# A change to a kernel

A Trainium2 kernel in raw Bass. Each change is traced through the code before it is run; then its result is given, and at the end why.

## The inputs

From the reference program:

~~~python
kernel_name = 'mk_prb_d1_jaxref_r4_f2e13b'
~~~

The reference program's inputs, by name, type and shape:

~~~text
L0_attn_x: float32 [16, 512, 256]
L0_attn_w_qkv: float32 [768, 256]
L0_attn_w_out: float32 [256, 256]
L0_ffn_wqkv: float32 [2, 256, 1536]
L0_ffn_q_scale: float32 [2, 64]
L0_ffn_k_scale: float32 [2, 64]
L0_ffn_wo: float32 [2, 512, 256]
L0_ffn_ln_g: float32 [2, 256]
L0_ffn_ln_b: float32 [2, 256]
L0_ffn_w1: float32 [2, 256, 1364]
L0_ffn_b1: float32 [2, 1364]
L0_ffn_w2: float32 [2, 682, 256]
L0_ffn_b2: float32 [2, 256]
~~~

## The kernel

This version passes the check below. Parts that the changes do not touch are left out, as marked.

~~~python
from contextlib import ExitStack
import numpy as np
import concourse.bass as bass
from concourse import mybir
ALU = mybir.AluOpType
ACT = mybir.ActivationFunctionType
AX = mybir.AxisListType
F32, F16, BF16, I32 = mybir.dt.float32, mybir.dt.float16, mybir.dt.bfloat16, mybir.dt.int32
P = 128
WSCALE = 1024.0
KBOOST = 32.0
EPS = 1e-5
# ... lines 13 to 18 left out
    def up(self, I, n=1):
        self.seen[I.id] = self.seen.get(I.id, 0) + n
        return self.sem, n
    def at(self, I, n):
        return self.sem, I.b * self.per + (n + 1)
# ... lines 24 to 30 left out
class Section:
    def __init__(self, name, steps, loop=None):
        self.name, self.steps, self.loop = name, steps, loop
class PsumPlan:
    def __init__(self, pools, sections, tiles_of, outer, slow):
# ... lines 36 to 38 left out
        for sec in sections:
# ... lines 40 to 42 left out
            last_step = {(step[1].id, key): n for n, step in enumerate(sec.steps["PE"]) for key, _, _ in tiles_of(step)}
            f0, e0 = dict(fills), dict(frees)
            for n, step in enumerate(sec.steps["PE"]):
# ... lines 46 to 59 left out
            rounds = sec.loop[1] - sec.loop[0] if sec.loop else 1
            self.per_loop[sec.name] = {s: (fills[s] - f0[s], frees[s] - e0[s]) for s in slots}
            for s in slots:
                fills[s] = f0[s] + rounds * (fills[s] - f0[s])
                frees[s] = e0[s] + rounds * (frees[s] - e0[s])
        self.per_outer = {s: (fills[s], frees[s]) for s in slots}
ENGINES = ("PE", "ACT", "DVE", "POOL", "SP")
def woven(order, **streams):
    found = {}
    for engine in ENGINES:
        found[engine] = []
        for word in (order if isinstance(order, str) else order[engine]).split():
            stream, step = word.split(".")
            kind, *r = step.split(",")
            if stream in streams:
                found[engine].append((kind, streams[stream], *[int(v) for v in r]))
    return found
def joined(*parts):
    return {engine: [step for part in parts for step in part[engine]] for engine in ENGINES}
# ... lines 79 to 109 left out
class Walk:
    def __init__(self, phase, eng, name, batches_per_outer=0):
        self.ph, self.eng, self.name, self.bpo = phase, eng, name, batches_per_outer
    def run(self, steps, layer=None):
        for sec in self.ph.sections:
            if sec.loop:
                with self.eng.Fori(sec.loop[0], sec.loop[1]) as i:
# ... lines 117 to 131 left out
    def _count(self, s, base, which):
        v = base
        if self.sec.loop:
            v = v + (self.i - self.sec.loop[0]) * self.ph.plan.per_loop[self.sec.name][s][which]
# ... lines 136 to 141 left out
    def is_free(self, *key):
        s, _, frees, _ = self.ph.plan.tile[(self.sec.name, self.I.id) + key]
        return At((self.ph.free[s], self._count(s, frees, 1) + 1), frees)
    def is_drained(self, *key):
        s, _, frees, n_free = self.ph.plan.tile[(self.sec.name, self.I.id) + key]
        return At((self.ph.free[s], self._count(s, frees + n_free, 1) + 1), frees + n_free)
    def wait(self, a, b):
        if a[0] is b[0]:
            self.eng.wait_ge(*max(a, b, key=lambda at: at.count))
        else:
            self.eng.wait_ge(*a)
            self.eng.wait_ge(*b)
# ... lines 154 to 166 left out
def rope_tables(T, Dh):
    half = Dh // 2
    inv = (np.float32(1.0) / np.float32(10000.0) ** (np.arange(half, dtype=np.float32) / np.float32(half))).astype(np.float32)
    ang = (np.arange(T, dtype=np.float32)[None, :] * inv[:, None]).astype(np.float64)
    freq = (np.arange(P) // (P // 2 // half)) % half
# ... lines 172 to 197 left out
def full_attention_phase(nc, counts, x, w_qkv, w_out, out, attn_res):
    B, T, D = x.shape
    NT, NC = T // P, D // P
    H = 16
    DH = D // H
# ... lines 203 to 209 left out
    S = P // 2
# ... lines 211 to 213 left out
    last = B - 1
    order = {
        "PE": """T.M2,3,0,0 B.M1,0,0 B.M1,0,1 T.M2,3,0,1 T.M2,3,1,0 T.M2,3,1,1 T.MV,3,0,0 T.MV,3,0,1 B.M1,1,0 T.MV,3,1,0 T.MV,3,1,1
               T.M2,3,2,0 B.M1,1,1 B.M1,2,0 T.M2,3,2,1 B.M1,2,1 T.MV,3,2,0 T.MV,3,2,1 T.M2,3,3,0 T.M2,3,3,1 B.M1,3,0 T.MV,3,3,0
               B.M1,3,1 B.M1,4,0 A.XT B.M1,4,1 B.MM,0 T.MV,3,3,1 T.MO,3 B.M1,5,0 B.M1,5,1 A.PQ,0 T.MT A.PQ,1 B.M1,6,0 T.MP B.M2,0,0,0
               B.M2,0,0,1 B.M1,6,1 B.MV,0,0,0 B.MV,0,0,1 B.M2,0,1,0 B.M1,7,0 B.M2,0,1,1 B.M1,7,1 B.M2,0,2,0 B.M2,0,2,1 B.MV,0,1,0
               B.MV,0,1,1 B.M1,8,0 B.M2,0,3,0 B.M1,8,1 B.MM,1 B.M1,9,0 A.PV B.M1,9,1 B.M2,0,3,1 B.MV,0,2,0 B.MV,0,2,1 B.M1,10,0
# ... lines 221 to 225 left out
        "ACT": """T.M2,3,0,0 T.M2,3,0,1 T.M2,3,1,0 T.M2,3,1,1 T.MV,3,0,0 T.MV,3,0,1 T.MV,3,1,0 T.MV,3,1,1 T.M2,3,2,0 T.M2,3,2,1
               T.MV,3,2,0 T.MV,3,2,1 T.M2,3,3,0 T.M2,3,3,1 A.XT B.MM,0 T.MV,3,3,0 T.MV,3,3,1 T.MT A.SP,0 B.M2,0,0,0 B.M2,0,0,1
               B.MV,0,0,0 B.MV,0,0,1 B.M2,0,1,0 B.M2,0,1,1 B.M2,0,2,0 B.M2,0,2,1 B.MV,0,1,0 B.MV,0,1,1 B.M2,0,3,0 B.MM,1 A.PV
               B.M2,0,3,1 B.MV,0,2,0 B.MV,0,2,1 B.M2,1,0,0 A.SP,1 B.M2,1,0,1 B.MV,0,3,0 B.MV,0,3,1 B.M2,1,1,0 B.M2,1,1,1 B.MV,1,0,0
# ... lines 230 to 232 left out
        "DVE": """B.M1,0,0 B.M1,0,1 A.LN,0 B.M1,1,0 B.M1,1,1 B.M1,2,0 B.M1,2,1 A.LN,2 B.M1,3,0 B.M1,3,1 B.M1,4,0 A.XT B.M1,4,1 B.M1,5,0
               T.MO,3 B.M1,5,1 A.PQ,0 T.MT A.PQ,1 B.M1,6,0 T.MP B.M1,6,1 B.M1,7,0 B.M1,7,1 B.M1,8,0 B.M1,8,1 B.M1,9,0 B.M1,9,1
               B.M1,10,0 B.M1,10,1 B.M1,11,0 B.M1,11,1 B.MO,0 B.M1,12,0 B.M1,12,1 B.M1,13,0 B.M1,13,1 B.M1,14,0 B.M1,14,1 B.M1,15,0
               B.M1,15,1 B.MO,1 B.MO,2""",
        "POOL": """A.LN,1 A.PQ,0 A.PQ,1 A.SP,0 A.SP,1""",
        "SP": """A.LX T.XR A.LS B.MM,0 A.ST,0 A.ST,1 B.MM,1 A.ST,2 T.MP A.ST,3 A.ST,4 B.MM,2 A.ST,5 A.ST,6 A.ST,7 B.MM,3""",
    }
    def a(name, par, add, first=False):
        return Inst(name, par, add, first)
    sections = [
        Section("start", woven(order, A=a("A_0", 0, lambda i: 0, True))),
        Section("first", joined(woven(order, B=a("B_0", 0, lambda i: 0), A=a("A_1", 1, lambda i: 1)),
                                woven(order, B=a("B_1", 1, lambda i: 1), T=a("T_0", 0, lambda i: 0), A=a("A_2", 0, lambda i: 2)))),
        Section("pairs", joined(woven(order, B=a("B_even", 0, lambda i: i * 2), T=a("T_odd", 1, lambda i: i * 2 - 1),
                                      A=a("A_odd", 1, lambda i: i * 2 + 1)),
                                woven(order, B=a("B_odd", 1, lambda i: i * 2 + 1), T=a("T_even", 0, lambda i: i * 2),
                                      A=a("A_even", 0, lambda i: i * 2 + 2))), loop=(1, B // 2 - 1)),
        Section("end", joined(woven(order, B=a("B_14", 0, lambda i: last - 1), T=a("T_13", 1, lambda i: last - 2),
                                    A=a("A_15", 1, lambda i: last)),
                              woven(order, B=a("B_15", 1, lambda i: last), T=a("T_14", 0, lambda i: last - 1)),
                              woven(order, T=a("T_15", 1, lambda i: last)))),
    ]
    pools = {"pair": ["p0", "p1", "p2"], "acc": ["o0", "o1"]}
    def tiles_of(step):
        kind, I, *r = step
        return {
            "XT": lambda: [(("XT",), "pair", 1)],
            "PQ": lambda: [(("PQ", *r), "pair", 1)],
            "PV": lambda: [(("PV",), "pair", 1)],
# ... lines 262 to 269 left out
    with ExitStack() as ctx:
# ... lines 271 to 275 left out
        wq_h, wq_l = sb("wq_h", [P, NC, 3 * D], F16), sb("wq_l", [P, NC, 3 * D], F16)
        wo_h, wo_l = sb("wo_h", [P, NC, D], F16), sb("wo_l", [P, NC, D], F16)
        cos_t, sin_t = sb("cos", [P, T], F32), sb("sin", [P, 2, T], F32)
        ident, identf = sb("ident", [P, P], F16), sb("identf", [P, P], F32)
        xin, xr = sb("xin", [P, NT, D], F32), sb("xr", [P, NT, D], F32)
        res, xn = sb("res", [P, NT, D], F32), sb("xn", [P, NT, D], F32)
# ... lines 282 to 291 left out
        OT = [sb(f"OT{r}", [P, T], F32) for r in range(2)]
        rden, on = sb("rden", [P, NT * HG], F32), sb("on", [P, NT, D], F32)
        oT_h, oT_l = sb("oT_h", [P, NC, T], F16), sb("oT_l", [P, NC, T], F16)
        mark_r = sb("mark_r", [1, 1], F32)
        mark_v = sb("mark_v", [1, 1], F32)
        stage_q = QT[1][:, :, :].rearrange("p h t -> p (h t)").bitcast(F32)[:, 0:NC * 3 * D].rearrange("p (c n) -> p c n", c=NC)
        stage_o = QT[1][:, :, :].rearrange("p h t -> p (h t)").bitcast(F32)[:, NC * 3 * D:NC * 4 * D].rearrange("p (c n) -> p c n", c=NC)
# ... lines 299 to 318 left out
        def _(pe):
            w = Walk(ph, pe, "PE")
# ... lines 321 to 324 left out
            def xt(I):
                pe.wait_ge(*xn_ready.at(I, NT))
                pe.wait_ge(*w.is_free("XT"))
                for c in range(NC):
                    for t in range(NT):
                        mm = pe.transpose(psum[w.slot("XT")][:, c * T + t * P:c * T + (t + 1) * P],
                                          xn[:, t, c * P:(c + 1) * P], identf[:])
                mm.then_inc(*w.fills("XT"))
            def pq(I, i):
                w.wait(w.is_drained("XT"), w.is_free("PQ", i))
                for half in range(2):
                    n0 = i * D + half * P
                    for c in range(NC):
                        for k, (a_, b_) in enumerate(((wq_h, xT_h), (wq_l, xT_h), (wq_h, xT_l))):
                            mm = pe.matmul(psum[w.slot("PQ", i)][:, half * T:(half + 1) * T], a_[:, c, n0:n0 + P], b_[:, c, :],
                                           start=(c == 0 and k == 0), stop=(c == NC - 1 and k == 2))
                mm.then_inc(*w.fills("PQ", i))
            def pv(I):
                pe.wait_ge(*w.is_free("PV"))
                for t in range(NT):
                    for c in range(NC):
                        for k, (a_, b_) in enumerate(((xT_h, wq_h), (xT_h, wq_l), (xT_l, wq_h))):
                            mm = pe.matmul(psum[w.slot("PV")][:, t * D:(t + 1) * D], a_[:, c, t * P:(t + 1) * P],
                                           b_[:, c, 2 * D:3 * D], start=(c == 0 and k == 0), stop=(c == NC - 1 and k == 2))
                mm.then_inc(*w.fills("PV"))
            def m1(I, h, u):
                if h == u == 0:
                    pe.wait_ge(*stacked.at(I, stacked.per))
                pe.wait_ge(*w.is_free("M1", h, u))
                pr, t = h // 2, 2 * (h % 2) + u
                for e in range(2):
                    mm = pe.matmul(psum[w.slot("M1", h, u)][:, e * T:(e + 1) * T],
                                   QT[I.par][e * S:e * S + KR, pr, t * P:(t + 1) * P], KT[I.par][e * S:e * S + KR, pr, :],
                                   start=True, stop=True)
                mm.then_inc(*w.fills("M1", h, u))
            def mmax(I, g):
                w.wait(w.is_drained("M1", (g + 1) * HG - 1, NT // 2 - 1), w.is_free("MM", g))
# ... lines 362 to 365 left out
            def m2(I, g, kt, u):
                if kt == u == 0:
                    pe.wait_ge(*mrow_done.at(I, 32 * (g + 1)))
                pe.wait_ge(*w.is_free("M2", g, kt, u))
                pr = g * HG // 2 + u
                for e in range(2):
                    rows = slice(e * S, e * S + KR + 1)
# ... lines 373 to 375 left out
            def mv_(I, g, kt, u):
                if kt == u == 0:
                    pe.wait_ge(*w.is_free("MV", g))
                pe.wait_ge(*w.is_drained("M2", g, kt, u))
# ... lines 380 to 386 left out
            def mo(I, g):
                w.wait(w.is_drained("MV", g), w.is_free("MO", g))
                for t in range(NT):
                    mm = pe.transpose(psum[w.slot("MO", g)][:, t * P:(t + 1) * P], OT[g % 2][:, t * P:(t + 1) * P], identf[:])
                mm.then_inc(*w.fills("MO", g))
            def mt(I):
                w.wait(w.is_drained("MO", NG - 1), w.is_free("MT"))
# ... lines 394 to 398 left out
            def mp(I):
                w.wait(w.is_drained("MT"), w.is_free("MP"))
                for t in range(NT):
                    for c in range(NC):
                        for k, (a_, b_) in enumerate(((oT_h, wo_h), (oT_h, wo_l), (oT_l, wo_h))):
                            mm = pe.matmul(psum[w.slot("MP")][:, t * D:(t + 1) * D], a_[:, c, t * P:(t + 1) * P],
                                           b_[:, c, :], start=(c == 0 and k == 0), stop=(c == NC - 1 and k == 2))
                mm.then_inc(*w.fills("MP"))
            w.run({"XT": xt, "PQ": pq, "PV": pv, "M1": m1, "MM": mmax, "M2": m2, "MV": mv_, "MO": mo, "MT": mt, "MP": mp})
        @block.scalar
        def _(act):
            w = Walk(ph, act, "ACT")
            act.wait_ge(w_loaded, 16)
            act.activation(wq_h[:, :, 0:D], stage_q[:, :, 0:D], ACT.Copy, scale=WSCALE * DH ** -0.5).then_inc(w_hi, 1)
            act.activation(wq_h[:, :, D:3 * D], stage_q[:, :, D:3 * D], ACT.Copy, scale=WSCALE).then_inc(w_hi, 1)
# ... lines 414 to 417 left out
            def xt(I):
                act.wait_ge(*w.is_full("XT"))
                act.activation(xT_h[:].rearrange("p c t -> p (c t)"), psum[w.slot("XT")][:, :], ACT.Copy)\
                    .then_inc(*xT_h_ready.up(I))
            def pv(I):
                if I.id not in ("A_0", "A_1"):
                    act.wait_ge(*rden_late.before(I, 2))
                act.wait_ge(*w.is_full("PV"))
                act.activation(vm[I.par][:, :, :, 0:DH], psum[w.slot("PV")][:, :].rearrange("p (t h d) -> p t h d", t=NT, h=H),
                               ACT.Copy, scale=1 / WSCALE).then_inc(*w.frees("PV"))
# ... lines 428 to 447 left out
            def mv_(I, g, kt, u):
# ... lines 449 to 451 left out
                act.activation(OT[g % 2][:], psum[w.slot("MV", g)][:, :], ACT.Copy)\
# ... lines 453 to 457 left out
            w.run({"XT": xt, "PV": pv, "SP": sp_, "MM": mmax, "M2": m2, "MV": mv_, "MT": mt})
        @block.vector
        def _(dve):
            w = Walk(ph, dve, "DVE")
            dve.wait_ge(w_hi, 1)
            dve.scalar_tensor_tensor(wq_l[:, :, 0:D], stage_q[:, :, 0:D], WSCALE * DH ** -0.5, wq_h[:, :, 0:D],
                                     ALU.mult, ALU.subtract).then_inc(w_lo, 1)
            dve.wait_ge(w_hi, 2)
            dve.scalar_tensor_tensor(wq_l[:, :, D:3 * D], stage_q[:, :, D:3 * D], WSCALE, wq_h[:, :, D:3 * D],
# ... lines 467 to 470 left out
            for m in KT:
                for e in range(2):
                    dve.memset(m[e * S + S // 2:(e + 1) * S, :, :], 1.0).then_inc(const_done, 1)
# ... lines 474 to 481 left out
            def ln_statistics(I, link):
# ... lines 483 to 486 left out
                dve.memset(mark_v[:], 0.0)
# ... lines 488 to 497 left out
            def xt(I):
                dve.wait_ge(*xT_h_ready.at(I, 1))
                dve.tensor_tensor(xT_l[:].rearrange("p c t -> p (c t)"), psum[w.slot("XT")][:, :],
                                  xT_h[:].rearrange("p c t -> p (c t)"), ALU.subtract)\
                    .then_inc(*w.frees("XT"))
# ... lines 503 to 537 left out
            w.run({"LN": ln, "XT": xt, "PQ": pq, "M1": m1, "MO": mo, "MT": mt, "MP": mp})
        @block.gpsimd
        def _(pool):
# ... lines 541 to 563 left out
            def pq(I, i):
                pool.wait_ge(*w.is_drained("PQ", i))
# ... lines 566 to 569 left out
            w.run({"LN": ln, "PQ": pq, "SP": sp_})
        @block.sync
        def _(sp):
            hold = lambda at: stop(sp, at, sp_held)
            w = Walk(ph, sp, "SP")
# ... lines 575 to 581 left out
            def stack(I, k):
                i, pair = divmod(k, 4)
                dst, order_ = ((QT, (hi, lo, hi)), (KT, (hi, hi, lo)))[i]
                e, half = divmod(pair, 2)
# ... lines 586 to 588 left out
                for part, src in enumerate(order_):
                    r0 = e * S + part * DH + half * HB
                    sp.dma_start(dst[I.par][r0:r0 + HB, :, :], src[i][e * S:(e + 1) * S, half, :]).then_inc(*stacked.up(I, 16))
# ... lines 592 to 601 left out
            def mmax(I, g):
                hold(w.is_drained("MM", g))
                for e in range(2):
                    sp.dma_start(QT[I.par][e * S + KR:e * S + KR + 1, g * HG // 2:(g + 1) * HG // 2, :],
                                 mT[e * HG // 2:(e + 1) * HG // 2, :]).then_inc(*mrow_done.up(I, 16))
            def mp(I):
                hold(w.is_drained("MP"))
                sp.dma_start(res_v[I.b], res[:]).then_inc(*res_stored.up(I, 16))
            w.run({"LX": lx, "XR": xr_, "LS": ls, "ST": stack, "MM": mmax, "MP": mp})
            end = Inst("after", 0, None)
            end.b = B
            hold(xn_stored.at(end, 0))
            hold(res_stored.at(end, 0))
    return ph.measured()
def layers_phase(nc, counts, wqkv, q_scale, k_scale, wo, ln_g, ln_b, w1, b1, w2, b2, out, attn_res):
    B, T, D = out.shape
    L = wqkv.shape[0]
    NT, NC = T // P, D // P
    W = P
    INNER = wo.shape[1]
    H = 8
    DH = INNER // H
    NP_ = H // 2
    HID = w2.shape[1]
    NF = -(-HID // P)
    TAIL = HID - (NF - 1) * P
    NK = 2 * (NT - 1) * W + W
    G32 = 32
    HALF = P // 2
    base_cos, base_sin = xpos_tables(T, DH, W, 8.0)
    cos_d = nc.inline_tensor(base_cos, name="xpos_cos").ap()
    sin_d = nc.inline_tensor(base_sin, name="xpos_sin").ap()
    last_only = np.zeros((L, 1), np.float32)
# ... lines 635 to 652 stand in the diff
    sections = [
# ... lines 654 to 664 stand in the diff
    def tiles_of(step):
        kind, I, *r = step
        return {
            "WB": lambda: [(("WB",), "pair", 1)],
            "XT": lambda: [(("XT",), "pair", 1)],
            "QK": lambda: [(("QK", *r), "pair", 1)],
            "V": lambda: [(("V", *r), "pair", 1)],
            "ST": lambda: [(("STa", *r), "pair", 1), (("STb", *r), "pair", 1)],
            "L1": lambda: [(("L1", 2 * r[0] + e), "pair", 1) for e in range(2)],
            "LM": lambda: [(("LM",), "pair", 1)],
            "L2": lambda: [(("L2", 2 * r[0] + e), "pair", 1) for e in range(2)],
            "PV": lambda: [(("PV", *r), "pair", 1)],
            "OT": lambda: [(("OT", *r), "pair", 1)],
            "WO": lambda: [(("WO",), "pair", 1 if r[0] == 0 else None)],
            "XH": lambda: [(("XH",), "pair", 1)],
            "W1": lambda: [(("W1", *r), "pair", 1)],
            "W2": lambda: [(("W2",), "pair", 1 if r[0] == 0 else None)],
        }.get(kind, lambda: [])()
    with ExitStack() as ctx:
        def sb(name, shape, dt):
            return ctx.enter_context(nc.sbuf_tensor("f_" + name, shape, dt))
        ph = Phase(nc, ctx, "f", counts, pools, sections, tiles_of, outer=L, slow={"QK": 2.5})
        psum = {s: ctx.enter_context(nc.psum_tensor("f_" + s, [P, 1024], F32)) for s in pools["pair"]}
        wq_h, wq_l = sb("wq_h", [P, NC, 3 * INNER], F16), sb("wq_l", [P, NC, 3 * INNER], F16)
        wo_h, wo_l = sb("wo_h", [P, NP_, D], F16), sb("wo_l", [P, NP_, D], F16)
        w1_h, w1_l = sb("w1_h", [P, NC, 2 * HID], F16), sb("w1_l", [P, NC, 2 * HID], F16)
        wt_h, wt_l = [sb(n, [P, NC, HALF + TAIL], F16) for n in ("wt_h", "wt_l")]
        w2_h, w2_l = sb("w2_h", [P, NF, D], F16), sb("w2_l", [P, NF, D], F16)
        cos_t, sin_t = sb("cos", [P, NT, 2, DH], F32), sb("sin", [P, NT, 2, DH], F32)
        qk_scale, lng, lnb = sb("qk_scale", [P, 2, DH], F32), sb("lng", [P, NC], F32), sb("lnb", [P, NC], F32)
        b1_t, bias, b2_t = sb("b1", [P, 2, NF], F32), sb("bias", [P, 2, NF], F32), sb("b2", [P, D], F32)
# ... lines 696 to 698 left out
        xs = sb("xs", [P, NT, D], F32)
# ... lines 700 to 710 left out
        Pall = sb("Ph", [P, 4, 2, NK], F16)
        Pp = [Pall[:, r] for r in range(4)]
        rden, on = sb("rden", [P, NP_, 2, NT], F32), sb("on", [P, NT, INNER], F32)
        oT_h, oT_l = sb("oT_h", [P, NP_, T], F16), sb("oT_l", [P, NP_, T], F16)
        x1, x1s, xb = sb("x1", [P, NT, D], F32), sb("x1s", [P, NT, D // 2], F32), sb("xb", [P, NT, D], F32)
        stats, mv = sb("stats", [P, NT, 2, 6], F32), sb("mv", [P, NT, 2], F32)
        var, rstd, tmp = sb("var", [P, NT], F32), sb("rstd", [P, NT], F32), sb("tmp", [P, NT], F32)
        xh = sb("xh", [P, NT, D], F32)
        xhT_h, xhT_l = sb("xhT_h", [P, NC, T], F16), sb("xhT_l", [P, NC, T], F16)
        G, hp_ = [[sb(f"{n}{r}", [P, T], F32) for r in range(k)] for n, k in (("G", 2), ("hp", 3))]
        hT_h, hT_l = sb("hT_h", [P, NF, T], F16), sb("hT_l", [P, NF, T], F16)
        ar, xr = xh, sb("xr", [P, NT, D], F32)
        mark_v, mark_p = sb("mark_v", [1, 1], F32), sb("mark_p", [1, 1], F32)
        mark_l = sb("mark_l", [1, H], F32)
        mark_x, mark_h = sb("mark_x", [1, 1], F32), sb("mark_h", [1, 1], F32)
        st_q = qkt[:].rearrange("p h t -> p (h t)").bitcast(F32)[:, 0:NC * 3 * INNER].rearrange("p (c n) -> p c n", c=NC)
        st_1 = Pall[:].rearrange("p r e k -> p (r e k)").bitcast(F32)[:, 0:NC * 2 * HID].rearrange("p (c n) -> p c n", c=NC)
        st_2 = hT_h[:].rearrange("p f t -> p (f t)").bitcast(F32).rearrange("p (f n) -> p f n", f=NF)
        st_o = u[0][:].rearrange("p (f n) -> p f n", f=NP_)
        S = ph.new_signal
        wq_loaded, w1_loaded, wo_loaded, tables_loaded = S("wq_loaded"), S("w1_loaded"), S("wo_loaded"), S("tables_loaded")
        w_hi, w_lo, w1_scaled, tables_done = S("w_hi"), S("w_lo"), S("w1_scaled"), S("tables_done")
        x_loaded, xT_h_ready, sq_ready, rn_link = S("x_loaded"), S("xT_h_ready"), S("sq_ready"), S("rn_link")
        bt_used, u_ready, hi_ready, ss_ready, stack_ready = S("bt_used"), S("u_ready"), S("hi_ready"), S("ss_ready"), S("stack_ready")
        rden_ready, oT_h_ready = S("rden_ready"), S("oT_h_ready")
        negm_ready = S("negm_ready")
        rn_ready = S("rn_ready")
        x1_ready, shifted, ar_loaded, xb_ready, z_ready = S("x1_ready"), S("shifted"), S("ar_loaded"), S("xb_ready"), S("z_ready")
        ln_link, xh_ready, xhT_h_ready = S("ln_link"), S("xh_ready"), S("xhT_h_ready")
# ... lines 740 to 745 stand in the diff
        N_CONST, N_MASK = 7, 12
        out_v = out.rearrange("b (t p) d -> b p t d", p=P)
        res_v = attn_res.rearrange("b (t p) d -> b p t d", p=P)
        block = ctx.enter_context(nc.Block())
        def q_hi(r):
            return qst[r][:].rearrange("p h (s d) -> p (h s) d", s=2).rearrange("p (c x) d -> p c x d", x=4)[:, :, 0::3, :]
        def q_lo(r):
            return qst[r][:].rearrange("p h (s d) -> p (h s) d", s=2).rearrange("p (c x) d -> p c x d", x=4)[:, :, 1:3, :]
        def layer_inst(layer):
            I = Inst("layer", 0, None)
            I.b = layer
            return I
        def rows(f):
            return P if f < NF - 1 else TAIL
        def hidden(g, f):
            return slice(g * HID + f * P, g * HID + f * P + rows(f))
        @block.tensor
        def _(pe):
            w = Walk(ph, pe, "PE", B)
            pe.wait_ge(const_done, N_CONST)
            pe.wait_ge(mask_done, N_MASK)
            def weight_bias(I):
                K = layer_inst(w.layer)
                pe.wait_ge(*w1_loaded.at(K, w1_loaded.per))
                pe.wait_ge(*w.is_free("WB"))
                for g in range(2):
                    for f in range(NF):
                        for c in range(NC):
                            mm = pe.matmul(psum[w.slot("WB")][0:rows(f), g * NF + f:g * NF + f + 1],
# ... lines 775 to 778 left out
            def to_columns(key, src, ready):
                pe.wait_ge(*ready)
                pe.wait_ge(*w.is_free(key))
# ... lines 782 to 786 left out
            def xt(I):
                to_columns("XT", xs, x_loaded.at(I, 16))
            def qk(I, t):
                pe.wait_ge(*xT_ready.at(I, 1))
                pe.wait_ge(*w.is_free("QK", t))
                project("QK", t, (0, INNER))
# ... lines 793 to 800 left out
            def v_(I, t):
                pe.wait_ge(*xT_ready.at(I, 1))
                pe.wait_ge(*w.is_free("V", t))
                project("V", t, (2 * INNER,))
            def st(I, t):
                for key, ready, parts in (("STa", q_lo_ready, (qst, khh)), ("STb", stack_ready, (klt,))):
                    pe.wait_ge(*ready.at(I, t + 1))
                    pe.wait_ge(*w.is_free(key, t))
# ... lines 809 to 814 left out
            def l1(I, hp):
                w.wait(w.is_drained("STa", NT - 1), w.is_free("L1", 2 * hp))
                pe.wait_ge(*w.is_free("L1", 2 * hp + 1))
                tiles = [psum[w.slot("L1", 2 * hp + e)] for e in range(2)]
# ... lines 819 to 823 left out
                for n in range(NT):
                    lo = 1 if n == 0 else 0
                    for e, ps in enumerate(tiles):
                        half = slice(e * HALF, (e + 1) * HALF)
                        mm = pe.matmul(ps[:, (2 * n + lo) * W:2 * (n + 1) * W], QT[half, 2 * hp + e, n * W:(n + 1) * W],
                                       KH[half, 2 * hp + e, (n - 1 + lo) * W:(n + 1) * W], start=False, stop=True, skip_group_check=True)
                        if n == NT - 1:
                            mm.then_inc(*w.fills("L1", 2 * hp + e))
            def lm(I):
                pe.wait_ge(*negm_ready.at(I, 1))
                pe.wait_ge(*w.is_free("LM"))
                ps = psum[w.slot("LM")][:, :].bitcast(BF16)
                for t in range(NT):
                    mm = pe.transpose(ps[:, t * P:(t + 1) * P], negm4[:, t].rearrange("p g h -> p (g h)"), identb[:])
                mm.then_inc(*w.fills("LM"))
            def l2(I, hp):
                w.wait(w.is_drained("LM"), w.is_free("L2", 2 * hp))
                pe.wait_ge(*w.is_free("L2", 2 * hp + 1))
                def dst(e, j):
                    return psum[w.slot("L2", 2 * hp + e)][:, 2 * j * W:2 * j * W + min(2 * W, T - j * W)]
                def q(j):
                    return slice(j * W, j * W + min(2 * W, T - j * W))
                for j0 in range(2):
                    for e in range(2):
                        for j in (j0, j0 + 2):
                            g = slice((2 * e + j // 2) * G32, (2 * e + j // 2 + 1) * G32)
                            pe.matmul(dst(e, j), sel[g, 2 * hp + e, :], mT[g, q(j)], start=(j0 == 0), stop=False, skip_group_check=True)
                for e in range(2):
                    h = 2 * hp + e
                    for j in range(NT):
                        pe.matmul(dst(e, j), KH[:, h, j * W:(j + 1) * W], QT[:, h, q(j)], start=False, stop=False, skip_group_check=True)
                for j in range(NT):
                    for e in range(2):
                        half = slice(e * HALF, (e + 1) * HALF)
                        mm = pe.matmul(dst(e, j), KL[half, hp, j * W:(j + 1) * W], QT[half, 2 * hp + e, q(j)], start=False, stop=True,
                                       skip_group_check=True)
                        if j == NT - 1:
                            mm.then_inc(*w.fills("L2", 2 * hp + e))
            def pv(I, hp):
                pe.wait_ge(*p_lo_ready.at(I, 2 * hp + 2))
                pe.wait_ge(*w.is_free("PV", hp))
                for e in range(2):
                    h = 2 * hp + e
                    for t in range(NT):
                        for j in range(max(t - 1, 0), t + 1):
                            at = 2 * j + t - j
                            dst = psum[w.slot("PV", hp)][:, e * T + t * (DH + 1):e * T + (t + 1) * (DH + 1)]
                            p_hi, p_lo = [Pp[h % 4][:, part, at * W:(at + 1) * W] for part in range(2)]
                            pe.matmul(dst, p_hi, vl[:, j, h, 0:DH + 1], start=(t == 0), stop=False, skip_group_check=True)
                            pe.matmul(dst[:, 0:DH], p_hi, vl[:, j, h, DH + 1:], start=False, stop=False, skip_group_check=True)
# ... lines 874 to 880 stand in the diff
                                          on[:, t, c * P:(c + 1) * P], identf[:])
                mm.then_inc(*w.fills("OT", half))
            def to_rows(key, tiles, cs, n_k, parts, w_h, w_l):
                for t in tiles:
                    for c in cs:
                        for k, (a_, b_) in enumerate(((parts[0], w_h), (parts[0], w_l), (parts[1], w_h))):
                            mm = pe.matmul(psum[w.slot(key)][:, t * D:(t + 1) * D], a_[:, c, t * P:(t + 1) * P], b_[:, c, :],
                                           start=(c == 0 and k == 0 and t % 2 == 0), stop=(c == n_k - 1 and k == 2),
                                           skip_group_check=True)
                return mm
            def wo_(I, c):
                pe.wait_ge(*w.is_drained("OT", c // 2))
                if c == 0:
                    pe.wait_ge(*w.is_free("WO"))
                mm = to_rows("WO", range(NT), (c,), NP_, (oT_h, oT_l), wo_h, wo_l)
                if c == NP_ - 1:
                    mm.then_inc(*w.fills("WO"))
            def xh_(I):
                to_columns("XH", xh, xh_ready.at(I, 1))
            def w1_(I, f):
                pe.wait_ge(*xhT_ready.at(I, 1))
                pe.wait_ge(*w.is_free("W1", f))
                if f == NF - 1:
                    for c in range(NC):
                        for k, (a_, b_) in enumerate(((wt_h, xhT_h), (wt_l, xhT_h), (wt_h, xhT_l))):
                            mm = pe.matmul(psum[w.slot("W1", f)][0:HALF + TAIL, 0:T], a_[:, c, :], b_[:, c, :],
                                           start=(c == 0 and k == 0), stop=(c == NC - 1 and k == 2))
                    mm.then_inc(*w.fills("W1", f))
                    return
                for g in range(2):
                    for c in range(NC):
                        for k, (a_, b_) in enumerate(((w1_h, xhT_h), (w1_l, xhT_h), (w1_h, xhT_l))):
                            mm = pe.matmul(psum[w.slot("W1", f)][0:rows(f), g * T:(g + 1) * T], a_[:, c, hidden(g, f)], b_[:, c, :],
                                           start=(c == 0 and k == 0), stop=(c == NC - 1 and k == 2))
                mm.then_inc(*w.fills("W1", f))
            def w2_(I, part):
                if part == 0:
                    pe.wait_ge(*w.is_free("W2"))
                pe.wait_ge(*hl_ready.at(I, NF * (part + 1) // 3))
                mm = to_rows("W2", range(NT), range(NF * part // 3, NF * (part + 1) // 3), NF, (hT_h, hT_l), w2_h, w2_l)
                if part == 2:
                    mm.then_inc(*w.fills("W2"))
            with pe.Fori(0, L) as layer:
                w.run({"WB": weight_bias, "XT": xt, "QK": qk, "V": v_, "ST": st, "L1": l1, "LM": lm, "L2": l2, "PV": pv,
                       "OT": ot, "WO": wo_, "XH": xh_, "W1": w1_, "W2": w2_}, layer)
        @block.scalar
        def _(act):
# ... lines 928 to 943 left out
            def xt(I):
                act.wait_ge(*v_hi_ready.before(I, 1))
                act.wait_ge(*w.is_full("XT"))
                act.activation(xT_h[:, :, 1:T + 1], psum[w.slot("XT")][:, :].rearrange("p (c t) -> p c t", c=NC), ACT.Copy)\
                    .then_inc(*xT_h_ready.up(I))
            def qk(I, t):
                act.wait_ge(*w.is_full("QK", t))
                if t > 0:
                    act.wait_ge(*ss_ready.at(I, t))
                act.activation(sq[:], psum[w.slot("QK", t)][:, :], ACT.Square).then_inc(*sq_ready.up(I))
            def v_(I, t):
                act.wait_ge(*w.is_full("V", t))
                act.activation(vl[:, t, :, 0:DH], psum[w.slot("V", t)][:, 0:INNER].rearrange("p (h d) -> p h d", h=H), ACT.Copy,
# ... lines 957 to 972 left out
            def lm(I):
                act.wait_ge(*w.is_full("LM"))
                act.activation(mT[:], psum[w.slot("LM")][:, :].bitcast(BF16)[:, 0:T], ACT.Copy).then_inc(*w.frees("LM"))
            def l2(I, hp):
                for h in (2 * hp, 2 * hp + 1):
                    act.wait_ge(*w.is_full("L2", h))
                    if h >= 2:
                        act.wait_ge(*p_lo_ready.at(I, h - 1))
                    act.activation(Pl[h % 2][:], psum[w.slot("L2", h)][:, 0:NK], ACT.Exp, scale=1 / KBOOST)\
                        .then_inc(*w.frees("L2", h))
            def p_hi(I, hp):
                if hp >= 2:
                    act.wait_ge(*w.is_full("PV", hp - 2))
                for h in (2 * hp, 2 * hp + 1):
                    act.wait_ge(*masked.at(I, 2 * h + 2))
                    act.activation(Pp[h % 4][:, 0, :], Pl[h % 2][:], ACT.Copy).then_inc(*p_hi_ready.up(I))
            def ot(I, half):
                act.wait_ge(*w.is_full("OT", half))
                act.activation(oT_h[:, 2 * half:2 * half + 2, :].rearrange("p c t -> p (c t)"), psum[w.slot("OT", half)][:, :], ACT.Copy)\
                    .then_inc(*oT_h_ready.up(I))
            def xh_(I):
                act.wait_ge(*w.is_full("XH"))
                act.activation(xhT_h[:].rearrange("p c t -> p (c t)"), psum[w.slot("XH")][:, :], ACT.Copy).then_inc(*xhT_h_ready.up(I))
            def w1_(I, f):
                n = rows(f)
                act.wait_ge(*w.is_full("W1", f))
                gates = psum[w.slot("W1", f)][0:n, T:2 * T] if f < NF - 1 else psum[w.slot("W1", f)][0:n, 0:T]
                act.activation(G[f % 2][0:n, :], gates, ACT.Gelu, bias=bias[0:n, 1, f:f + 1],
                               scale=1 / WSCALE).then_inc(*g_ready.up(I))
            def h1(I, f):
                n = rows(f)
                act.wait_ge(*w.is_drained("W1", f))
# ... lines 1005 to 1007 left out
            with act.Fori(0, L) as layer:
                w.run({"WB": weight_hi, "XT": xt, "QK": qk, "V": v_, "HI": hi, "ST": st, "LM": lm, "L2": l2, "PH": p_hi, "OT": ot,
                       "XH": xh_, "W1": w1_, "H1": h1}, layer)
        @block.vector
        def _(dve):
            w = Walk(ph, dve, "DVE", B)
# ... lines 1014 to 1023 left out
            dve.memset(mark_v[:], 0.0).then_inc(const_done, 1)
            dve.wait_ge(const_done, N_CONST - 2)
            dve.memset(mark_v[:], 0.0).then_inc(const_done, 2)
# ... lines 1027 to 1062 left out
            def xt(I):
                dve.wait_ge(*xT_h_ready.at(I, 1))
                dve.tensor_tensor(xT_l[:, :, 1:T + 1], psum[w.slot("XT")][:, :].rearrange("p (c t) -> p c t", c=NC),
                                  xT_h[:, :, 1:T + 1], ALU.subtract).then_inc(*w.frees("XT"))
                dve.memset(mark_x[:], 0.0).then_inc(*xT_ready.up(I))
            def qk(I, t):
                ps = psum[w.slot("QK", t)]
# ... lines 1070 to 1084 left out
                ins.then_inc(*w.frees("QK", t))
            def v_(I, t):
                dve.wait_ge(*v_hi_ready.at(I, t + 1))
                dve.scalar_tensor_tensor(vl[:, t, :, DH + 1:], psum[w.slot("V", t)][:, 0:INNER].rearrange("p (h d) -> p h d", h=H),
                                         1 / WSCALE, vl[:, t, :, 0:DH], ALU.mult, ALU.subtract).then_inc(*w.frees("V", t))
            def p_lo(I, hp):
                for h in (2 * hp, 2 * hp + 1):
                    dve.wait_ge(*p_hi_ready.at(I, h + 1))
                    dve.tensor_tensor(Pp[h % 4][:, 1, :], Pl[h % 2][:], Pp[h % 4][:, 0, :], ALU.subtract).then_inc(*p_lo_ready.up(I))
            def rn_(I):
                def link(ins):
                    ins.then_inc(*rn_link.up(I))
                    dve.wait_ge(*rn_link.now(I))
                def flat(m):
                    return m[:].rearrange("p t h -> p (t h)")
                dve.wait_ge(*ss_ready.at(I, NT))
                dve.wait_ge(*u_ready.before(I, 1))
                link(dve.tensor_scalar(flat(ss), flat(ss), (NORM_MIN * WSCALE) ** 2, None, ALU.max))
                rsqrt(dve, link, flat(ss), flat(rn), flat(rt))
                dve.memset(mark_v[:], 0.0).then_inc(*rn_ready.up(I))
            def sh(I, t):
                dve.wait_ge(*hi_ready.at(I, t + 1))
                dve.tensor_tensor(klt[t][:].rearrange("p (h d) -> p h d", h=H), u[t][:, INNER:].rearrange("p (h d) -> p h d", h=H),
                                  khh[t][:, :, 0:DH], ALU.subtract).then_inc(*stack_ready.up(I))
            def l1(I, hp):
                for h in (2 * hp, 2 * hp + 1):
                    dve.wait_ge(*w.is_full("L1", h))
                    dve.tensor_reduce(negm[:, :, h], psum[w.slot("L1", h)][:, :].rearrange("p (n k) -> p n k", n=NT),
                                      AX.X, ALU.max, negate=True).then_inc(*w.frees("L1", h))
            def lm(I):
                dve.wait_ge(*w.is_drained("L1", H - 1))
                dve.tensor_copy(negm4[:, :, :, 0:H], negm[:].unsqueeze(2).to_broadcast([P, NT, P // G32, H])).then_inc(*negm_ready.up(I))
            def pv(I, hp):
                dve.wait_ge(*w.is_full("PV", hp))
                ps = psum[w.slot("PV", hp)][:, :].rearrange("p (e r) -> p e r", e=2)[:, :, 0:NT * (DH + 1)]\
                    .rearrange("p e (t d) -> p e t d", t=NT)
                dve.reciprocal(rden[:, hp], ps[:, :, :, DH]).then_inc(*rden_ready.up(I))
# ... lines 1122 to 1127 stand in the diff
                                  oT_h[:, 2 * half:2 * half + 2, :].rearrange("p c t -> p (c t)"), ALU.subtract)\
                    .then_inc(*w.frees("OT", half))
            def wo_(I, c):
                if c < NP_ - 1:
                    return
                dve.wait_ge(*w.is_full("WO"))
                dve.wait_ge(*xr_loaded.at(I, 16))
                dve.wait_ge(*shifted.before(I, 1))
                dve.wait_ge(*xb_ready.before(I, 1))
                dve.scalar_tensor_tensor(x1[:].rearrange("p t d -> p (t d)"), psum[w.slot("WO")][:, :], 1 / WSCALE,
                                         xr[:].rearrange("p t d -> p (t d)"), ALU.mult, ALU.add).then_inc(*w.frees("WO"))
                dve.memset(mark_v[:], 0.0).then_inc(*x1_ready.up(I))
            def zb(I):
                dve.wait_ge(*xb_ready.at(I, 1))
                dve.wait_ge(*ar_loaded.at(I, 16))
                dve.scalar_tensor_tensor(xb[:].rearrange("p t d -> p (t d)"), ar[:].rearrange("p t d -> p (t d)"), is_last[:, 0:1],
                                         xb[:].rearrange("p t d -> p (t d)"), ALU.mult, ALU.add).then_inc(*z_ready.up(I))
            def ln(I):
                def link(ins):
                    ins.then_inc(*ln_link.up(I))
                    dve.wait_ge(*ln_link.now(I))
                dve.wait_ge(*z_ready.before(I, 1))
                dve.wait_ge(*shifted.at(I, 32))
                for t in range(NT):
                    dve.bn_stats(stats[:, t, 0, :], x1[:, t, 0:D // 2])
                    ins = dve.bn_stats(stats[:, t, 1, :], x1s[:, t, :])
                link(ins)
                dve.memset(mark_v[:], 0.0)
                for t in range(NT):
                    ins = dve.bn_aggr(mv[:, t, :], stats[:, t].rearrange("p a s -> p (a s)"))
# ... lines 1158 to 1160 left out
                for t in range(NT):
                    for i, src in enumerate((x1[:, t, 0:D // 2], x1s[:, t, :])):
                        ins = dve.tensor_scalar(xh[:, t, i * (D // 2):(i + 1) * (D // 2)], src, mv[:, t, 0:1], rstd[:, t:t + 1],
                                                ALU.subtract, ALU.mult)
                ins.then_inc(*xh_ready.up(I))
            def xh_(I):
                dve.wait_ge(*xhT_h_ready.at(I, 1))
                dve.tensor_tensor(xhT_l[:].rearrange("p c t -> p (c t)"), psum[w.slot("XH")][:, :],
                                  xhT_h[:].rearrange("p c t -> p (c t)"), ALU.subtract).then_inc(*w.frees("XH"))
                dve.memset(mark_h[:], 0.0).then_inc(*xhT_ready.up(I))
            def w1_(I, f):
# ... lines 1172 to 1176 left out
                dve.scalar_tensor_tensor(hp_[f % 3][0:n, :], psum[w.slot("W1", f)][r0:r0 + n, 0:T], bias[0:n, 0, f:f + 1],
                                         G[f % 2][0:n, :], ALU.add, ALU.mult).then_inc(*w.frees("W1", f))
            def w2_(I, part):
                if part < 2:
                    return
                dve.wait_ge(*w.is_full("W2"))
                dve.wait_ge(*z_ready.at(I, 1))
                dve.scalar_tensor_tensor(xb[:].rearrange("p t d -> p (t d)"), psum[w.slot("W2")][:, :], 1 / WSCALE,
                                         xb[:].rearrange("p t d -> p (t d)"), ALU.mult, ALU.add).then_inc(*w.frees("W2"))
            with dve.Fori(0, L) as layer:
                w.run({"WB": weights, "XT": xt, "QK": qk, "V": v_, "PL": p_lo, "RN": rn_, "SH": sh, "L1": l1, "LM": lm, "PV": pv, "OT": ot, "WO": wo_,
                       "LN": ln, "ZB": zb, "XH": xh_, "W1": w1_, "W2": w2_}, layer)
        @block.gpsimd
        def _(pool):
# ... lines 1191 to 1209 left out
            def qk(I, t):
                pool.wait_ge(*w.is_drained("QK", t))
# ... lines 1212 to 1225 left out
            def l2(I, hp):
                for h in (2 * hp, 2 * hp + 1):
                    pool.wait_ge(*w.is_drained("L2", h))
# ... lines 1229 to 1235 left out
            def ls(I):
                pool.wait_ge(*x1_ready.at(I, 1))
                pool.wait_ge(*y_stored.at(I, 0))
                pool.tensor_tensor(xb[:], x1[:], b2_t[:].unsqueeze(1).to_broadcast([P, NT, D]), ALU.add).then_inc(*xb_ready.up(I))
            with pool.Fori(0, L) as layer:
                w.run({"QK": qk, "NM": nm, "SQ": sq_, "H1": h1, "L2": l2, "LS": ls}, layer)
        @block.sync
        def _(sp):
            hold = lambda at: stop(sp, at, sp_held)
            w = Walk(ph, sp, "SP", B)
# ... lines 1246 to 1279 left out
            def lx(I):
                hold(x1_ready.at(I, 1))
                hold(xh_ready.before(I, 1))
                sp.dma_start(x1s[1:P, :, :], x1[0:P - 1, :, D // 2:D]).then_inc(*shifted.up(I, 16))
                sp.dma_start(x1s[0:1, 1:NT, :], x1[P - 1:P, 0:NT - 1, D // 2:D]).then_inc(*shifted.up(I, 16))
# ... lines 1285 to 1287 left out
            def w2_(I, part):
                if part < 2:
                    return
                hold(w.is_drained("W2"))
                sp.dma_start(out_v[I.local], xb[:]).then_inc(*y_stored.up(I, 16))
            with sp.Fori(0, L) as layer:
                w.run({"WB": weights, "XT": xt, "XR": xr_, "LX": lx, "XH": xh_, "W2": w2_}, layer)
# ... lines 1295 to 1306 left out
    at = np.arange(n).reshape(3, -1)
# ... lines 1308 to 1324 left out
~~~

## The check

Each version is built for the chip and then run in the instruction-level simulator with its race detector on. The run must end, and the outputs must be finite and agree with the reference within bounds. A version can fail by a data race, a semaphore race, a deadlock, NaN or inf, wrong values, a read of memory that it has not written, or a refusal by the build. The simulator fills memory that was never written with NaN and refuses most reads of bytes that still belong to an earlier tile. The race detector takes semaphore waits and drains, with what follows from them, as order. Queue order serves between TensorE's matmuls and transposes, except in the row-tile case below; on another engine it does not order a compute instruction's write after an earlier compute instruction's read, whatever the distance. It also counts as data races, when nothing orders them, two engines on one PSUM bank and 32-partition quadrant, reads included; two matmuls from different row tiles of one tiling mode into one bank and quadrant; and two Pool instructions in which different Q7 cores both read or both write the same 16 partitions, the cores being counted from each operand's start partition. A wait on an engine's compute instruction covers its earlier compute instructions. Most reads of SBUF or PSUM bytes last written under another tensor's name are refused, padding included.

## Change 1, to the kernel above

~~~diff
--- before.py
+++ after.py
@@ -635,18 +635,16 @@
     last_only[L - 1] = 1.0
     last_only_d = nc.inline_tensor(last_only, name="last_only").ap()
     order = {
-        "PE": """C.V,0 C.V,1 C.V,2 C.V,3 A.XT C.ST,0 A.QK,0 C.ST,1 A.QK,1 C.ST,2 A.QK,2 C.ST,3 A.QK,3 F.W1,0 F.W1,1 C.L1,0 C.L1,1
-               F.W1,2 C.L1,2 C.L1,3 F.W1,3 F.W1,4 F.W1,5 C.LM F.W2,0 C.L2,0 F.W2,1 F.W2,2 C.L2,1 C.PV,0 C.L2,2 C.L2,3 C.PV,1 C.PV,2
-               C.OT,0 C.PV,3 N.XH C.OT,1 C.WO,0 C.WO,1 C.WO,2 C.WO,3""",
-        "ACT": """C.V,0 C.V,1 C.V,2 C.V,3 A.XT C.ST,0 A.QK,0 C.ST,1 A.QK,1 C.ST,2 A.QK,2 C.ST,3 A.QK,3 F.W1,0 F.W1,1 F.H1,0 F.W1,2
-               F.H1,1 F.W1,3 F.H1,2 F.W1,4 F.H1,3 F.W1,5 C.LM F.H1,4 F.H1,5 A.HI,0 C.L2,0 C.PH,0 C.L2,1 C.PH,1 C.L2,2 C.PH,2 C.L2,3 C.PH,3 C.OT,0 A.HI,1 N.XH
-               C.OT,1 A.HI,2 A.HI,3""",
-        "DVE": """C.V,0 C.V,1 C.V,2 C.V,3 A.XT A.QK,0 A.QK,1 A.QK,2 A.QK,3 F.W1,0 F.W1,1 C.L1,0 C.L1,1 F.W1,2 C.L1,2 C.L1,3 C.LM A.RN F.W1,3 F.W1,4 F.W1,5
-               F.W2,0 C.PL,0 N.LN F.W2,1 F.W2,2 C.PL,1 A.SH,0 C.PV,0 C.PL,2 C.PL,3 C.PV,1 C.PV,2 C.OT,0 C.PV,3 N.XH C.OT,1 C.WO,0 C.WO,1 C.WO,2 C.WO,3 A.SH,1
+        "PE": """C.V,0 C.V,1 C.V,2 C.V,3 D.OT,0 A.XT D.OT,1 C.ST,0 A.QK,0 C.ST,1 A.QK,1 C.ST,2 A.QK,2 C.ST,3 A.QK,3 D.WO,0 D.WO,1 D.WO,2 D.WO,3 F.W1,0 F.W1,1 C.L1,0 C.L1,1
+               F.W1,2 C.L1,2 C.L1,3 F.W1,3 F.W1,4 F.W1,5 C.LM F.W2,0 C.L2,0 F.W2,1 F.W2,2 C.L2,1 C.PV,0 C.L2,2 C.L2,3 C.PV,1 C.PV,2 C.PV,3 N.XH""",
+        "ACT": """C.V,0 C.V,1 C.V,2 C.V,3 D.OT,0 A.XT D.OT,1 C.ST,0 A.QK,0 C.ST,1 A.QK,1 C.ST,2 A.QK,2 C.ST,3 A.QK,3 F.W1,0 F.W1,1 F.H1,0 F.W1,2
+               F.H1,1 F.W1,3 F.H1,2 F.W1,4 F.H1,3 F.W1,5 C.LM F.H1,4 F.H1,5 A.HI,0 C.L2,0 C.PH,0 C.L2,1 C.PH,1 C.L2,2 C.PH,2 C.L2,3 C.PH,3 A.HI,1 N.XH A.HI,2 A.HI,3""",
+        "DVE": """C.V,0 C.V,1 C.V,2 C.V,3 D.OT,0 A.XT D.OT,1 A.QK,0 A.QK,1 A.QK,2 A.QK,3 D.WO,0 D.WO,1 D.WO,2 D.WO,3 F.W1,0 F.W1,1 C.L1,0 C.L1,1 F.W1,2 C.L1,2 C.L1,3 C.LM A.RN F.W1,3 F.W1,4 F.W1,5
+               F.W2,0 C.PL,0 N.LN F.W2,1 F.W2,2 C.PL,1 A.SH,0 C.PV,0 C.PL,2 C.PL,3 C.PV,1 C.PV,2 C.PV,3 N.XH A.SH,1
                A.SH,2 N.ZB A.SH,3""",
         "POOL": """A.QK,0 A.QK,1 A.QK,2 A.QK,3 F.H1,0 F.H1,1 F.H1,2 A.NM,0 F.H1,3 F.H1,4 F.H1,5 A.SQ,0 C.L2,0 C.L2,1 A.NM,1 C.L2,2 C.L2,3
                N.LS A.SQ,1 A.NM,2 A.SQ,2 A.NM,3 A.SQ,3""",
-        "SP": """F.W2,0 A.XT N.LX F.W2,1 F.W2,2 C.XR N.XH""",
+        "SP": """F.W2,0 A.XT N.LX F.W2,1 F.W2,2 D.XR N.XH""",
     }
     a = lambda n, add: Inst(n, 0, add)
     prep = a("prep", lambda i: 0)
@@ -654,11 +652,11 @@
         Section("weights", {engine: [("WB", prep)] for engine in ENGINES}),
         Section("first", woven(order, A=a("A_first", lambda i: 0))),
         Section("second", woven(order, A=a("A_second", lambda i: 1), C=a("C_second", lambda i: 0))),
-        Section("third", woven(order, A=a("A_third", lambda i: 2), C=a("C_third", lambda i: 1), N=a("N_third", lambda i: 0))),
-        Section("rounds", woven(order, A=a("A", lambda i: i), C=a("C", lambda i: i - 1), N=a("N", lambda i: i - 2),
-                                F=a("F", lambda i: i - 3)), loop=(3, B)),
-        Section("last", joined(woven(order, C=a("C_last", lambda i: B - 1), N=a("N_late", lambda i: B - 2), F=a("F_later", lambda i: B - 3)),
-                               woven(order, N=a("N_last", lambda i: B - 1), F=a("F_late", lambda i: B - 2)),
+        Section("third", woven(order, A=a("A_third", lambda i: 2), C=a("C_third", lambda i: 1), D=a("D_third", lambda i: 0), N=a("N_third", lambda i: 0))),
+        Section("rounds", woven(order, A=a("A", lambda i: i), C=a("C", lambda i: i - 1), D=a("D", lambda i: i - 2),
+                                N=a("N", lambda i: i - 2), F=a("F", lambda i: i - 3)), loop=(3, B)),
+        Section("last", joined(woven(order, C=a("C_last", lambda i: B - 1), D=a("D_late", lambda i: B - 2), N=a("N_late", lambda i: B - 2), F=a("F_later", lambda i: B - 3)),
+                               woven(order, D=a("D_last", lambda i: B - 1), N=a("N_last", lambda i: B - 1), F=a("F_late", lambda i: B - 2)),
                                woven(order, F=a("F_last", lambda i: B - 1)))),
     ]
     pools = {"pair": ["p0", "p1", "p2", "p3"]}
@@ -740,6 +738,7 @@
         g_ready, hh_ready, hl_ready, y_stored = S("g_ready"), S("hh_ready"), S("hl_ready"), S("y_stored")
         q_lo_ready, hs_ready, masked = S("q_lo_ready"), S("hs_ready"), S("masked")
         p_hi_ready, p_lo_ready, v_hi_ready = S("p_hi_ready"), S("p_lo_ready"), S("v_hi_ready")
+        on_ready = S("on_ready")
         xT_ready, xhT_ready, xr_loaded = S("xT_ready"), S("xhT_ready"), S("xr_loaded")
         sp_held = ctx.enter_context(nc.semaphore("f_sp_held"))
         const_done, mask_zero, mask_done = [ctx.enter_context(nc.semaphore("f_" + n)) for n in ("const_done", "mask_zero", "mask_done")]
@@ -874,7 +873,8 @@
                             mm = pe.matmul(dst, p_lo, vl[:, j, h, 0:DH + 1], start=False, stop=(j == t), skip_group_check=True)
                 mm.then_inc(*w.fills("PV", hp))
             def ot(I, half):
-                w.wait(w.is_drained("PV", 2 * half + 1), w.is_free("OT", half))
+                pe.wait_ge(*on_ready.at(I, half + 1))
+                pe.wait_ge(*w.is_free("OT", half))
                 for c in (2 * half, 2 * half + 1):
                     for t in range(NT):
                         mm = pe.transpose(psum[w.slot("OT", half)][:, (c % 2) * T + t * P:(c % 2) * T + (t + 1) * P],
@@ -1122,6 +1122,9 @@
                 dve.wait_ge(*rden_ready.now(I))
                 dve.tensor_tensor(on[:, :, hp * P:(hp + 1) * P].rearrange("p t (e d) -> p e t d", e=2), ps[:, :, :, 0:DH],
                                   rden[:, hp].unsqueeze(3).to_broadcast([P, 2, NT, DH]), ALU.mult).then_inc(*w.frees("PV", hp))
+                if hp % 2:
+                    dve.wait_ge(*w.is_drained("PV", hp))
+                    dve.memset(mark_v[:], 0.0).then_inc(*on_ready.up(I))
             def ot(I, half):
                 dve.wait_ge(*oT_h_ready.at(I, half + 1))
                 dve.tensor_tensor(oT_l[:, 2 * half:2 * half + 2, :].rearrange("p c t -> p (c t)"), psum[w.slot("OT", half)][:, :],
~~~

### Trace

1. The diff, hunk by hunk.
   - Order strings: `OT` and `WO` leave stream C and become stream D on PE, ACT and DVE. They are placed after `C.V,3`, around `A.XT`, and after `A.QK,3`. On SP `C.XR` becomes `D.XR`, still after `N.LX`.
   - Sections: D runs image 0 in "third", i-2 in "rounds", B-2 and then B-1 in "last". N has the same image numbers.
   - New signal `on_ready`.
   - PE `ot` waits `on_ready.at(I, half + 1)` plus `is_free("OT", half)`, instead of `is_drained("PV", 2*half+1)`.
   - DVE `pv` adds, for hp = 1 and 3, a wait on its own drained count and a memset of `mark_v` that raises `on_ready`.

2. `on_ready` counts. `pv` runs under C with hp 0..3, so it raises the signal twice per image, at hp 1 and hp 3. `ot` under D asks for 1 (half 0) and 2 (half 1) of the same image. `at` uses `I.b * self.per + (n + 1)`, which depends on the image number and not on the stream name, so C for image 0 in "second" satisfies D for image 0 in "third". How `per` is measured is left out; with two raises per image it should be 2.

3. Does the new memset stand for the writes of `on`? `dve.wait_ge(*w.is_drained("PV", hp))` waits for the increment on the `tensor_tensor` that wrote columns hp*P onward. A wait on that instruction covers the hp-1 write before it. The memset increments after that wait, so PE reads finished bytes. `mark_v` is a [1, 1] SBUF tile written only by DVE memsets in the printed lines, and nothing printed reads it. The operand is legal.

4. Can `on` be overwritten before D reads it? It is one buffer. In a middle round i = 5, D.OT,0 and D.OT,1 read `on` of image 3, and C.PV,0 later writes `on` for image 4. On DVE, `pv` begins with `dve.wait_ge(*w.is_full("PV", hp))`, an increment of a PE matmul issued after D.OT,1 on PE. The Trainium skill's TensorE page states that matmuls start and complete in program order, so both transposes have finished reading. That wait closes the question.

5. `oT_h` and `oT_l`. ACT `ot` for image 3 writes `oT_h` after `is_full("OT", half)`, a PE increment later in PE's order than D.WO of image 2 in the previous round. The old readers are therefore done. DVE `ot` waits `oT_h_ready.at(I, half + 1)`, itself behind that fill. PE `wo_` waits `is_drained("OT", c // 2)`: c = 0, 1 on half 0 and c = 2, 3 on half 1. Ordered.

6. PSUM slots: D.OT takes two "pair" tiles, D.WO takes one at c = 0 and keeps it to c = 3, with no other tile allocated on PE between. The plan walks `sec.steps["PE"]`, so it follows the new order; its allocation lines are left out. Consumer orders on DVE and ACT (V, OT,0, XT, OT,1, QK, ..., WO) match PE's order. `ST` is filled on PE before QK but feeds L1 without a printed early consumer conflict.

7. The inputs of WO on DVE. `wo_` at c = 3 runs
   `dve.wait_ge(*w.is_full("WO"))`, `dve.wait_ge(*xr_loaded.at(I, 16))`, `dve.wait_ge(*shifted.before(I, 1))`, `dve.wait_ge(*xb_ready.before(I, 1))`, and only then writes `x1` and raises `x1_ready`. For D of image b the last two concern N of image b-1, which is in the previous round, so they can be met. Who raises `xr_loaded` for image b? The SP step `XR`, mapped by `"XR": xr_`. Its body is left out, but its name and operand tie it to this load.

8. The SP order in "third": with streams A, C, D and N and no F, `woven` keeps `A.XT N.LX D.XR N.XH`. N_third has image 0 and D_third has image 0. `lx` starts with `hold(x1_ready.at(I, 1))`, so SP stands until `x1` of image 0 is ready. `D.XR` of image 0 comes after it in the same queue.

9. Following the chain for image 0:
   - SP at N.LX needs `x1_ready` of image 0.
   - `x1_ready` is raised only in DVE `wo_`, stream D, image 0, in the same section.
   - That DVE step needs `xr_loaded.at(D_third, 16)`.
   - That count comes from D.XR on SP, behind N.LX.

   Was an earlier XR for image 0 issued? In "first" only A is present and in "second" only A and C; the string has `D.XR` and no `C.XR`, so neither section issues one. With the old order, "second" issued C.XR for image 0, and in "third" N.LX of image 0 preceded C.XR of image 1. The lag of one round kept that sound. With D and N carrying the same image, the lag is gone.

10. Could the hold fail to block? `hold = lambda at: stop(sp, at, sp_held)` has its body left out, but `lx` relies on it to protect the following DMA read of `x1`, so it must stop SP until the count arrives. Could `xr_loaded` start satisfied? The threshold for image 0 is `0 * per + (n + 1)` with n = 16, so 17. The offset of one suggests a start value of 1, still 16 short without the DMA. The wait is real.

11. The rest of the cycle: DVE stands at WO of image 0. PE has filled WO and goes on to L1, then needs DVE's `negm_ready` for LM. POOL's `ls` waits on `x1_ready` as well. No other engine raises `xr_loaded` in printed code. The "rounds" section (D = N = i-2) and "last" (B-2 with B-2, then B-1 with B-1) repeat the same cycle, but "third" of the first layer is met first.

12. Is there an earlier fault? Sections "first" and "second" run A and C only; C_second ends with `pv` and the new memset, ordered by step 3. No race, unwritten read or illegal operand was found before "third". The forecast is a deadlock between SP (N.LX holding for `x1_ready`) and DVE (WO waiting for `xr_loaded`), certain on every schedule. The residual doubt lies in the unseen bodies of `xr_` and `stop`.

Verdict before the run: it deadlocks (chance of passing: 3 in 100).

### Result

The version deadlocked.

~~~text
DeadlockException: Deadlock detected!
simulate(): machine quiescent with 42 timeline(s) still parked — deadlock:
  core 0 I-12721: parked on SemWait { wait: SyncWait { sync_type: semaphore, id: 166, ant_name: Some("f_rn_ready"), wait_mode: sem_ge_reg, wait_value: None, wait_reg: Some("Pool_tmp_12718") }, receive_overhead_ns: 35 }
  core 0 I-13301: parked on SemWait { wait: SyncWait { sync_type: semaphore, id: 167, ant_name: Some("f_x1_ready"), wait_mode: sem_ge_reg, wait_value: None, wait_reg: Some("SP_tmp_13290") }, receive_overhead_ns: 0 }
  core 0 I-13656: parked on SemWait { wait: SyncWait { sync_type: semaphore, id: 188, ant_name: Some("f_xr_loaded"), wait_mode: sem_ge_reg, wait_value: None, wait_reg: Some("DVE_tmp_11324") }, receive_overhead_ns: 11 }
  core 0 I-6750: parked on SemWait { wait: SyncWait { sync_type: semaphore, id: 144, ant_name: Some("f_free_p2"), wait_mode: sem_ge_reg, wait_value: None, wait_reg: Some("PE_tmp_6747") }, receive_overhead_ns: 29 }
[cut]
~~~

## Trying a fix

Step 9 of the trace found this fault: SP is parked on f_x1_ready in N.LX, and DVE on f_xr_loaded in WO, while D.XR stands behind N.LX. The parked f_rn_ready and f_free_p2 waits are likely followers. The repair to be tried issues D.XR before N.LX.

~~~diff
--- before.py
+++ after.py
@@ -645,5 +645,5 @@
         "POOL": """A.QK,0 A.QK,1 A.QK,2 A.QK,3 F.H1,0 F.H1,1 F.H1,2 A.NM,0 F.H1,3 F.H1,4 F.H1,5 A.SQ,0 C.L2,0 C.L2,1 A.NM,1 C.L2,2 C.L2,3
                N.LS A.SQ,1 A.NM,2 A.SQ,2 A.NM,3 A.SQ,3""",
-        "SP": """F.W2,0 A.XT N.LX F.W2,1 F.W2,2 D.XR N.XH""",
+        "SP": """F.W2,0 A.XT D.XR N.LX F.W2,1 F.W2,2 N.XH""",
     }
     a = lambda n, add: Inst(n, 0, add)
~~~

D.XR no longer needs x1 of its own image, so DVE WO can finish and release N.LX in every section. Overwriting xr stays ordered, because N.LX of the preceding image held for x1_ready after WO read xr. The per-image counts are unchanged. The remaining risk is an unseen hold in xr_ or the A.XT load, or a second fault in PSUM allocation or the moved OT and WO steps that the deadlock hid. Chance of passing: 85 in 100.

The patched version passed the check.

The run confirms that queueing `D.XR` ahead of `N.LX` ends the deadlock and that no second fault lay behind it; the patched version was not run on a chip. The patch cures the fault and keeps stream D whole. The load stays in WO's round, as it was before the change; the round that the old order had between the load and `N.LX` of the same image is not restored. The forecast's unseen hold in `xr_` or the A.XT load did not block. A place before `A.XT` would also put the load ahead of the hold, but was not run.

## Why change 1 failed

A queue whose next step holds for a result cannot issue the load that this result needs. The rule comes from the code. Before the change XR and WO both belonged to C, one image ahead of N, so the load behind `N.LX` was for a later image than the hold. A chip would hang too: the Trainium skill's page on debugging hangs names unsatisfiable semaphore waits as a cause. Not run on a chip.

The trace in hindsight. The forecast was right, and step 9 decided it.

Step 11 is false where it says PE "goes on to L1, then needs DVE's `negm_ready` for LM". PE cannot reach LM: L1 fills 8 tiles, there are 4 slots, and the stalled DVE frees none. Step 11 also cites Pool's `ls`; Pool stopped earlier, on its wait for `rn_ready`.

The deadlock settles the doubt of step 10, that the hold really blocks. The pass of the patched version, which only moves the load, bears out step 7, that `xr_loaded` depends on it. Both rested on the left-out bodies of `stop` and `xr_`. Step 2 rested on the unprinted measurement of `per`, step 6 on the left-out allocation lines of the plan; the patched version leaves both as the change made them, and it passed.

To carry over. When a consumer moves to a later pipeline stage, check on each queue whether the load that feeds it now stands behind a wait for that consumer's own result for the same image. A load that used to run one round ahead of that wait may have been what kept the two waits apart.
